# A change to a kernel

A Trainium2 kernel in Tile for eight cores. Each change is traced through the code before it is run; then its result is given, and at the end why.

## The inputs

From the reference program:

~~~python
kernel_name = 'mk_adaln_d2_jaxref_r4_4a64d1'
~~~

The reference program's inputs, by name, type and shape, before any split over the cores:

~~~text
L0_attn_x: bfloat16 [4, 2048, 256]
L0_attn_W_qk: bfloat16 [512, 256]
L0_attn_b_qk: bfloat16 [512]
L0_attn_lepe_w: bfloat16 [256, 1, 3]
L0_attn_lepe_b: bfloat16 [256]
L0_ffn_Win: bfloat16 [256, 64]
L0_ffn_bin_: bfloat16 [64]
L0_ffn_W1: bfloat16 [64, 16]
L0_ffn_b1: bfloat16 [64, 16]
L0_ffn_W2: bfloat16 [64, 16]
L0_ffn_b2: bfloat16 [64]
L0_ffn_Wout: bfloat16 [64, 256]
L0_ffn_bout: bfloat16 [256]
L0_c: bfloat16 [4, 256]
L0_wmod: bfloat16 [256, 1536]
L1_attn_Wq: bfloat16 [256, 256]
L1_attn_Wk: bfloat16 [256, 256]
L1_attn_Wv: bfloat16 [256, 256]
L1_attn_Wp: bfloat16 [256, 256]
L1_attn_bp: bfloat16 [256]
L1_ffn_w_gate: bfloat16 [704, 256]
L1_ffn_w_up: bfloat16 [704, 256]
L1_ffn_w_down: bfloat16 [256, 704]
L1_c: bfloat16 [4, 256]
L1_wmod: bfloat16 [256, 1536]
~~~

## The kernel

This version passes the check below.

~~~python
import concourse.bass as bass
import concourse.tile as tile
from concourse import mybir
from concourse.libnrt import (
    PhysicalAddress,
    get_dma_mask_from_physical,
    logical_to_physical_core_id,
)
from concourse.kernels.custom_comms.operand import DstId, remote_transfer
dt = mybir.dt
AF = mybir.ActivationFunctionType
ALU = mybir.AluOpType
AX = mybir.AxisListType
F32, F32R, BF16, F16, I32 = dt.float32, dt.float32r, dt.bfloat16, dt.float16, dt.int32
NODE = 128
CHIP = [list(range(8))]
SHIFT = 70.0
TWO22 = 1.5 * 4194304.0
def input_shard_spec():
    b = ("core_a", "core_b")
    return {
        "L0_attn_x": (b, "hbm", None),
        "L0_c": (b, None),
        "L1_c": (b, None),
    }
def phys_ids(slot):
    return [logical_to_physical_core_id(lg, slot, trn_type="TRN2") for lg in range(NODE)]
def peer_of(arm, rank_of):
    phys = phys_ids(arm.node_id_4 & 1)
    me_l = phys.index(arm.pa.phys)
    me_r = me_l % 8
    to_r = rank_of(me_r)
    pd = phys[me_l - me_r + to_r]
    mask = get_dma_mask_from_physical(arm.pa.phys, pd)
    pa = PhysicalAddress.from_phys(pd)
    return me_r, DstId(rid=pa.rid, pnc=pa.pnc), mask
def p2p(tc, name, src, dst_of, rank_of, acquire, n_from, nsend=16):
    same = phys_ids(0) == phys_ids(1)
    with tc.collective(replica_groups=CHIP, shared_outs=[acquire], sems=1, stream=name) as cc:
        for arm in tc.SwitchCoreId([mybir.EngineType.Pool], n=NODE if same else 4 * NODE):
            me, to, mask = peer_of(arm, rank_of)
            eng = [e for e in range(16) if mask >> e & 1][:nsend]
            assert len(eng) == nsend, (me, mask)
            cc.remote_dma_fused([
                remote_transfer(
                    dst_ids=[to], dma_engine_mask=sum(1 << e for e in eng),
                    remote_sem=cc.sems[0].sem, src=src, dst=dst_of(me),
                )
            ])
            if n_from(me):
                cc.wait_inc(cc.sems[0], n_from(me) * nsend, acquire=[acquire])
def kernel(tc, ins, outs):
    nc = tc.nc
    V, S, G, T = nc.vector, nc.scalar, nc.gpsimd, nc.tensor
    out = outs[0]
    xin = ins["L0_attn_x"]
    PSUM = bass.MemoryType.PSUM
    NT = 8
    cp_cm = tc.tile_pool(name="const", bufs=1)
    cp = cp_cm.__enter__()
    l0_cm = tc.tile_pool(name="l0", bufs=1)
    l0 = l0_cm.__enter__()
    xb = cp.tile([128, NT, 256], BF16, name="xb")
    for i in range(4):
        nc.sync.dma_start(out=xb[:, 2 * i:2 * i + 2, :], in_=xin[0, 256 * i:256 * (i + 1), :].rearrange("(t p) c -> p t c", p=128))
    wqk0 = l0.tile([128, 4, 256], BF16, name="wqk0")
    nc.scalar.dma_start(out=wqk0[:], in_=ins["L0_attn_W_qk"][:, :].rearrange("(t p) c -> p t c", p=128))
    c2 = l0.tile([2, 2, 128], BF16, name="c2")
    nc.scalar.dma_start(out=c2[0:2, 0, :], in_=ins["L0_c"][0, :].rearrange("(k p) -> k p", p=128))
    nc.scalar.dma_start(out=c2[0:2, 1, :], in_=ins["L1_c"][0, :].rearrange("(k p) -> k p", p=128))
    wm = []
    for l in range(2):
        w = l0.tile([128, 2, 1536], BF16, name=f"wm{l}", tag="wm")
        nc.gpsimd.dma_start(out=w[:], in_=ins[f"L{l}_wmod"][:, :].rearrange("(k p) c -> p k c", p=128))
        wm.append(w)
    wl1 = {}
    for n in ("q", "k", "v", "p"):
        w = l0.tile([128, 2, 256], BF16, name=f"w{n}")
        nc.scalar.dma_start(out=w[:], in_=ins[f"L1_attn_W{n}"][:, :].rearrange("(t p) c -> p t c", p=128))
        wl1[n] = w
    win = l0.tile([128, 2, 64], BF16, name="win")
    nc.scalar.dma_start(out=win[:], in_=ins["L0_ffn_Win"][:, :].rearrange("(k p) m -> p k m", p=128))
    rows = l0.tile([10, 128], BF16, name="rows")
    nc.scalar.dma_start(out=rows[0:4, :], in_=ins["L0_attn_b_qk"][:].rearrange("(k p) -> k p", p=128))
    nc.scalar.dma_start(out=rows[4:6, :], in_=ins["L0_attn_lepe_b"][:].rearrange("(k p) -> k p", p=128))
    nc.scalar.dma_start(out=rows[6:8, :], in_=ins["L0_ffn_bout"][:].rearrange("(k p) -> k p", p=128))
    nc.scalar.dma_start(out=rows[8:10, :], in_=ins["L1_attn_bp"][:].rearrange("(k p) -> k p", p=128))
    lw = l0.tile([128, 2, 3], BF16, name="lw")
    nc.sync.dma_start(out=lw[:], in_=ins["L0_attn_lepe_w"][:, 0, :].rearrange("(k p) t -> p k t", p=128))
    r24 = l0.tile([24, 128], BF16, name="r24")
    for i, n in enumerate(("W1", "b1", "W2")):
        nc.sync.dma_start(out=r24[8 * i:8 * i + 8, :], in_=ins[f"L0_ffn_{n}"][:, :].rearrange("(j m) h -> j (m h)", m=8))
    w1d = l0.tile([128, 16], BF16, name="w1d")
    nc.sync.dma_start(out=w1d[0:64, :], in_=ins["L0_ffn_W1"][:, :])
    nc.sync.dma_start(out=w1d[64:128, :], in_=ins["L0_ffn_W1"][:, :])
    bin2 = l0.tile([128, 1], BF16, name="bin2")
    nc.sync.dma_start(out=bin2[0:64, :], in_=ins["L0_ffn_bin_"][:].rearrange("(p o) -> p o", o=1))
    nc.sync.dma_start(out=bin2[64:128, :], in_=ins["L0_ffn_bin_"][:].rearrange("(p o) -> p o", o=1))
    woutp = l0.tile([128, 256], BF16, name="woutp")
    b2p = l0.tile([128, 1], BF16, name="b2p")
    V.memset(woutp[:], 0.0)
    V.memset(b2p[:], 0.0)
    for c in range(4):
        nc.sync.dma_start(out=woutp[32 * c:32 * c + 16, :], in_=ins["L0_ffn_Wout"][16 * c:16 * c + 16, :])
        nc.sync.dma_start(out=b2p[32 * c:32 * c + 16, :], in_=ins["L0_ffn_b2"][16 * c:16 * c + 16].rearrange("(p o) -> p o", o=1))
    wgu = []
    for n in ("gate", "up"):
        w = cp.tile([128, 6, 256], BF16, name=f"w{n}")
        V.memset(w[:, 5, :], 0.0)
        nc.gpsimd.dma_start(out=w[:, 0:5, :], in_=ins[f"L1_ffn_w_{n}"][0:640, :].rearrange("(t p) c -> p t c", p=128))
        nc.gpsimd.dma_start(out=w[0:64, 5, :], in_=ins[f"L1_ffn_w_{n}"][640:704, :])
        wgu.append(w)
    wdn = cp.tile([128, 2, 704], BF16, name="wdn")
    nc.gpsimd.dma_start(out=wdn[:], in_=ins["L1_ffn_w_down"][:, :].rearrange("(t p) c -> p t c", p=128))
    idf = cp.tile([128, 128], F32, name="idf")
    V.memset(idf[:], 1.0)
    G.affine_select(out=idf[:], in_=idf[:], pattern=[[-1, 128]], compare_op=ALU.is_equal, fill=0.0, base=0, channel_multiplier=1)
    idb = cp.tile([128, 128], BF16, name="idb")
    V.tensor_copy(out=idb[:], in_=idf[:])
    mask8 = cp.tile([128, 8], F32, name="mask8")
    V.memset(mask8[:], 1.0)
    G.affine_select(out=mask8[:], in_=mask8[:], pattern=[[-16, 8]], compare_op=ALU.is_ge, fill=0.0, base=0, channel_multiplier=1)
    G.affine_select(out=mask8[:], in_=mask8[:], pattern=[[16, 8]], compare_op=ALU.is_ge, fill=0.0, base=15, channel_multiplier=-1)
    ones = cp.tile([128, 128], F32, name="ones")
    V.memset(ones[:], 1.0)
    sel = cp.tile([128, 4, 32], F32, name="sel")
    V.memset(sel[:], 1.0)
    G.affine_select(out=sel[:], in_=sel[:], pattern=[[-32, 4], [0, 32]], compare_op=ALU.is_equal, fill=0.0, base=-16, channel_multiplier=1)
    nlo = cp.tile([128, 1], F32, name="nlo")
    V.memset(nlo[:], -1.0)
    G.affine_select(out=nlo[:], in_=nlo[:], pattern=[[0, 1]], compare_op=ALU.is_ge, fill=0.0, base=-64, channel_multiplier=1)
    nshift = cp.tile([128, 1], F32, name="nshift")
    V.memset(nshift[:], -SHIFT)
    par = cp.tile([128, 8, 2], F32, name="par")
    V.memset(par[:], 0.0)
    for i in range(8):
        V.memset(par[:, i, 1 - i % 2:2 - i % 2], 1.0)
    fl = cp.tile([128, 2], F32, name="fl")
    pid = nc.vector.partition_id()
    V.tensor_copy(out=fl[:], in_=par[:, bass.ds(pid, 1), :].rearrange("p a b -> p (a b)"))
    def rsqrt(out_ap, var_ap, pool, n):
        v = pool.tile([128, n], F32, name="rs_v")
        y = pool.tile([128, n], F32, name="rs_y")
        t = pool.tile([128, n], F32, name="rs_t")
        V.tensor_scalar(out=v[:], in0=var_ap, scalar1=1e-5, scalar2=None, op0=ALU.add)
        V.tensor_scalar(out=y[:].bitcast(I32), in0=v[:].bitcast(I32), scalar1=1, scalar2=None, op0=ALU.logical_shift_right)
        V.tensor_scalar(out=y[:].bitcast(I32), in0=y[:].bitcast(I32), scalar1=-1.0, scalar2=float(0x5F3759DF), op0=ALU.mult, op1=ALU.add)
        for it in range(3):
            V.tensor_tensor(out=t[:], in0=y[:], in1=y[:], op=ALU.mult)
            V.tensor_tensor(out=t[:], in0=t[:], in1=v[:], op=ALU.mult)
            V.tensor_scalar(out=t[:], in0=t[:], scalar1=-0.5, scalar2=1.5, op0=ALU.mult, op1=ALU.add)
            V.tensor_tensor(out=out_ap if it == 2 else y[:], in0=y[:], in1=t[:], op=ALU.mult)
    def ln_params(views, pool, P=128):
        n = len(views)
        st = pool.tile([128, n, 6], F32, name="ln_st")
        mv = pool.tile([128, n, 2], F32, name="ln_mv")
        r = pool.tile([128, n], F32, name="ln_r")
        m = pool.tile([128, n], F32, name="ln_m")
        for i, x_ in enumerate(views):
            V.bn_stats(out=st[:, i, :], in_=x_)
            V.bn_aggr(out=mv[:, i, :], in_=st[:, i, :])
        rsqrt(r[:], mv[:, :, 1], pool, n)
        V.scalar_tensor_tensor(out=m[:], in0=mv[:, :, 0], scalar=-1.0, in1=r[:], op0=ALU.mult, op1=ALU.mult)
        return r, m
    def quant(pool, x_, o_, nb, post, tiny=False):
        n = nb * 16
        xv = x_.rearrange("p (b k) -> p b k", k=16)
        am = pool.tile([128, nb], F32, name=f"q_am{nb}")
        V.tensor_reduce(out=am[:], in_=xv, axis=AX.X, op=ALU.max, apply_absolute_value=True)
        V.tensor_scalar(out=am[:], in0=am[:], scalar1=1.0 / 6.0, scalar2=1e-12, op0=ALU.mult, op1=ALU.max)
        inv = pool.tile([128, nb], F32, name=f"q_inv{nb}")
        V.reciprocal(out=inv[:], in_=am[:])
        xn = pool.tile([128, n], F32, name=f"q_xn{nb}", tag="q_xn")
        V.tensor_scalar(out=inv[:], in0=inv[:], scalar1=1.0 - 2.0 ** -23, scalar2=None, op0=ALU.mult)
        V.tensor_tensor(out=xn[:].rearrange("p (b k) -> p b k", k=16), in0=xv, in1=inv[:].unsqueeze(2).to_broadcast([128, nb, 16]), op=ALU.mult)
        mg = pool.tile([128, n], F32, name=f"q_mg{nb}", tag="q_mg")
        V.tensor_scalar(out=mg[:].bitcast(I32), in0=xn[:].bitcast(I32), scalar1=0x7F800000, scalar2=None, op0=ALU.bitwise_and)
        V.tensor_scalar(out=mg[:], in0=mg[:], scalar1=1.0, scalar2=TWO22, op0=ALU.max, op1=ALU.mult)
        V.tensor_tensor(out=xn[:], in0=xn[:], in1=mg[:], op=ALU.add)
        V.tensor_tensor(out=xn[:], in0=xn[:], in1=mg[:], op=ALU.subtract)
        if post != 1.0:
            V.tensor_scalar(out=am[:], in0=am[:], scalar1=post, scalar2=None, op0=ALU.mult)
        V.tensor_tensor(out=o_.rearrange("p (b k) -> p b k", k=16), in0=xn[:].rearrange("p (b k) -> p b k", k=16), in1=am[:].unsqueeze(2).to_broadcast([128, nb, 16]), op=ALU.mult)
    def signclamp(pool, ap, n):
        a = pool.tile([128, n], F32, name=f"sc{n}")
        V.tensor_scalar(out=a[:], in0=ap, scalar1=-1.0, scalar2=None, op0=ALU.mult)
        V.tensor_tensor(out=a[:], in0=a[:], in1=ap, op=ALU.max)
        V.tensor_scalar(out=a[:], in0=a[:], scalar1=0.25, scalar2=None, op0=ALU.max)
        s = pool.tile([128, n], F32, name=f"ss{n}")
        V.tensor_scalar(out=s[:], in0=ap, scalar1=0.0, scalar2=2.0, op0=ALU.is_ge, op1=ALU.mult)
        V.scalar_tensor_tensor(out=ap, in0=s[:], scalar=-1.0, in1=a[:], op0=ALU.add, op1=ALU.mult)
    xres = cp.tile([128, NT, 256], F32, name="xres")
    KT = cp.tile([128, 4, 2048], F16, name="KT")
    VT = cp.tile([128, 16, 16, 17], F32, name="VT")
    G.memset(VT[:, :, :, 16:17], 1.0)
    modB = [cp.tile([128, 6, 256], F32, name=f"modB{l}") for l in range(2)]
    WqP = l0.tile([128, 2, 16, 2, 16], BF16, name="WqP")
    WkP = l0.tile([128, 2, 16, 2, 16], BF16, name="WkP")
    WvT = l0.tile([128, 2, 256], BF16, name="WvT")
    WpT = cp.tile([128, 4, 256], F32, name="WpT")
    QA = cp.tile([128, 4, 1024], F16, name="QA")
    QB = cp.tile([128, 4, 1024], F16, name="QB")
    nlor = cp.tile([128, 1], F32, name="nlor")
    V.tensor_reduce(out=nlor[:], in_=idf[:].rearrange("p (r u d) -> p r u d", u=2, d=16)[:, :, 1, :], axis=AX.XY, op=ALU.add, negate=True)
    w2_cm = tc.tile_pool(name="wk", bufs=2)
    wk = w2_cm.__enter__()
    ps_cm = tc.tile_pool(name="ps", bufs=2, space=PSUM)
    ps = ps_cm.__enter__()
    modC = []
    for l in range(2):
        pc = ps.tile([128, 512], F32, name="pA")
        pcb = pc[:].bitcast(BF16)
        T.transpose(pcb[:, 0:2], c2[0:2, l, :], idb[0:2, 0:2])
        sc = wk.tile([128, 2], F32, name="sc")
        V.tensor_copy(out=sc[:], in_=pcb[:, 0:2])
        th = wk.tile([128, 2], F32, name="th")
        S.activation(th[:], sc[:], AF.Tanh, scale=0.5)
        V.tensor_scalar(out=th[:], in0=th[:], scalar1=1.0, scalar2=0.5, op0=ALU.add, op1=ALU.mult)
        V.tensor_tensor(out=sc[:], in0=sc[:], in1=th[:], op=ALU.mult)
        hl = wk.tile([128, 2, 2], BF16, name="hl")
        V.tensor_copy(out=hl[:, 0, :], in_=sc[:])
        V.tensor_tensor(out=hl[:, 1, :], in0=sc[:], in1=hl[:, 0, :], op=ALU.subtract)
        rep = wk.tile([128, 2, 2, 128], BF16, name="rep")
        V.tensor_copy(out=rep[:], in_=hl[:].unsqueeze(3).to_broadcast([128, 2, 2, 128]))
        for j in range(3):
            pm = ps.tile([128, 512], F32, name="pA")
            n = 0
            for k in range(2):
                for h in range(2):
                    T.matmul(pm[:], rep[:, h, k, :], wm[l][:, k, 512 * j:512 * j + 512], start=(n == 0), stop=(n == 3))
                    n += 1
            S.copy(out=modB[l][:, 2 * j:2 * j + 2, :].rearrange("p a b -> p (a b)"), in_=pm[:])
        for i in (2, 5):
            signclamp(wk, modB[l][:, i, :], 256)
        for i in (1, 4):
            V.tensor_scalar(out=modB[l][:, i, :], in0=modB[l][:, i, :], scalar1=1.0, scalar2=None, op0=ALU.add)
        mc = cp.tile([128, 6, 2], F32, name=f"modC{l}")
        pm = ps.tile([128, 512], F32, name="pA")
        for i in range(6):
            for k in range(2):
                T.transpose(pm[:, 2 * i + k:2 * i + k + 1], modB[l][0:1, i, 128 * k:128 * k + 128], idf[0:1, 0:1])
        V.tensor_copy(out=mc[:].rearrange("p a b -> p (a b)"), in_=pm[:, 0:12])
        modC.append(mc)
    SA, CA, GA, SB, CB, GB = range(6)
    def wtrans(dst_fn, src, nt, eng=None):
        for t in range(nt):
            for k in range(2):
                pw = ps.tile([128, 512], F32, name="pA")
                pwb = pw[:].bitcast(BF16)
                T.transpose(pwb[:, 0:128], src[:, t, 128 * k:128 * k + 128], idb[:])
                dst_fn(k, t, pwb[:, 0:128])
    WqkT = l0.tile([128, 2, 512], F32, name="WqkT")
    wtrans(lambda k, t, p: V.tensor_copy(out=WqkT[:, k, 128 * t:128 * t + 128], in_=p), wqk0, 4)
    pr = ps.tile([128, 512], F32, name="pA")
    prb = pr[:].bitcast(BF16)
    T.transpose(prb[:, 0:10], rows[:], idb[0:10, 0:10])
    T.transpose(prb[:, 16:40], r24[:], idb[0:24, 0:24])
    colC = cp.tile([128, 40], F32, name="colC")
    V.tensor_copy(out=colC[:, 0:10], in_=prb[:, 0:10])
    V.tensor_copy(out=colC[:, 16:40], in_=prb[:, 16:40])
    bkB = l0.tile([128, 256], F32, name="bkB")
    lbB = l0.tile([128, 256], F32, name="lbB")
    boB = l0.tile([128, 256], F32, name="boB")
    bpB = l0.tile([128, 256], F32, name="bpB")
    def rowbcast(dst, i0):
        pb = ps.tile([128, 512], F32, name="pA")
        for k in range(2):
            dg = wk.tile([128, 128], F32, name="dg")
            V.tensor_scalar(out=dg[:], in0=idf[:], scalar1=colC[:, i0 + k:i0 + k + 1], scalar2=None, op0=ALU.mult)
            T.matmul(pb[:, 128 * k:128 * k + 128], ones[:], dg[:], start=True, stop=True)
        V.tensor_copy(out=dst[:], in_=pb[:, 0:256])
    rowbcast(bkB, 2)
    rowbcast(lbB, 4)
    rowbcast(boB, 6)
    rowbcast(bpB, 8)
    V.tensor_tensor(out=lbB[:], in0=lbB[:], in1=modB[0][:, GA, :], op=ALU.mult)
    V.tensor_tensor(out=boB[:], in0=boB[:], in1=modB[0][:, GB, :], op=ALU.mult)
    V.tensor_tensor(out=bpB[:], in0=bpB[:], in1=modB[1][:, GA, :], op=ALU.mult)
    lwf = l0.tile([128, 2, 3], F32, name="lwf")
    V.tensor_tensor(out=lwf[:], in0=lw[:], in1=modC[0][:, GA, :].unsqueeze(2).to_broadcast([128, 2, 3]), op=ALU.mult)
    cdg = l0.tile([128, 2, 3, 128], F32, name="cdg")
    for k in range(2):
        for t in range(3):
            V.tensor_scalar(out=cdg[:, k, t, :], in0=idf[:], scalar1=lwf[:, k, t:t + 1], scalar2=None, op0=ALU.mult)
    winD = l0.tile([128, 2, 2, 64], F32, name="winD")
    V.tensor_copy(out=winD[:], in_=win[:].unsqueeze(2).to_broadcast([128, 2, 2, 64]))
    m64 = wk.tile([128, 64], F32, name="m64")
    V.tensor_tensor(out=m64[:], in0=idf[:, 0:64], in1=idf[:, 64:128], op=ALU.add)
    Wex = l0.tile([128, 64, 16], F32R, name="Wex")
    V.tensor_tensor(out=Wex[:], in0=m64[:].unsqueeze(2).to_broadcast([128, 64, 16]), in1=w1d[:].unsqueeze(1).to_broadcast([128, 64, 16]), op=ALU.mult)
    Wct = l0.tile([128, 8, 32], F32, name="Wct")
    V.memset(Wct[:], 0.0)
    for j in range(8):
        o = 8 * (j % 2)
        V.tensor_scalar(out=Wct[:, j, o:o + 8], in0=mask8[:], scalar1=colC[:, 32 + j:33 + j], scalar2=None, op0=ALU.mult)
    binf = l0.tile([128, 1], F32, name="binf")
    V.tensor_copy(out=binf[:], in_=bin2[:])
    b2f = l0.tile([128, 1], F32, name="b2f")
    V.tensor_copy(out=b2f[:], in_=b2p[:])
    WoG = l0.tile([128, 256], F32, name="WoG")
    V.tensor_tensor(out=WoG[:], in0=woutp[:], in1=modB[0][:, GB, :], op=ALU.mult)
    def dup(w):
        def f(k, t, p):
            V.tensor_copy(out=w[:, k, 8 * t:8 * t + 8, :, :], in_=p.rearrange("p (r d) -> p r d", d=16).unsqueeze(2).to_broadcast([128, 8, 2, 16]))
        return f
    wtrans(dup(WqP), wl1["q"], 2)
    wtrans(dup(WkP), wl1["k"], 2)
    wtrans(lambda k, t, p: V.tensor_copy(out=WvT[:, k, 128 * t:128 * t + 128], in_=p), wl1["v"], 2)
    wpp = l0.tile([128, 2, 16, 32], BF16, name="wpp")
    V.memset(wpp[:], 0.0)
    for t in range(2):
        V.tensor_copy(out=wpp[:, t, :, 0:16], in_=wl1["p"][:, t, :].rearrange("p (r d) -> p r d", d=16))
    for t in range(2):
        for g in range(4):
            pw = ps.tile([128, 512], F32, name="pA")
            pwb = pw[:].bitcast(BF16)
            T.transpose(pwb[:, 0:128], wpp[:, t, 4 * g:4 * g + 4, :].rearrange("p a b -> p (a b)"), idb[:])
            V.tensor_tensor(out=WpT[:, g, 128 * t:128 * t + 128], in0=pwb[:, 0:128], in1=modB[1][:, GA, 128 * t:128 * t + 128], op=ALU.mult)
    hT = l0.tile([128, 2, 1026], F32, name="hT")
    xnr = l0.tile([128, NT, 2, 130], F32, name="xnr")
    V.memset(xnr[:, :, :, 128:130], 1.0)
    r0, m0 = ln_params([xb[:, t, :] for t in range(NT)], wk)
    for t in range(NT):
        V.tensor_scalar(out=xnr[:, t, :, 0:128], in0=xb[:, t, :].rearrange("p (k c) -> p k c", k=2), scalar1=r0[:, t:t + 1], scalar2=m0[:, t:t + 1], op0=ALU.mult, op1=ALU.add)
    def to_chan(dst, src_of, t4, mc, sh, sc_, off):
        for k in range(2):
            pt = ps.tile([128, 512], F32, name="pA")
            for j in range(4):
                T.transpose(pt[:, 128 * j:128 * j + 128], src_of(4 * t4 + j, k), idf[:])
            S.activation(dst[:, k, off + 512 * t4:off + 512 * t4 + 512], pt[:], AF.Identity, scale=mc[:, sc_, k:k + 1], bias=mc[:, sh, k:k + 1])
    for t4 in range(2):
        to_chan(hT, lambda t, k: xnr[:, t, k, 0:128], t4, modC[0], SA, CA, 1)
    kv_ps = [ps.tile([128, 512], F32, name=f"pkv{k}", bufs=1) for k in range(2)]
    for t in range(NT):
        pk = ps.tile([128, 512], F32, name="pA")
        for k in range(2):
            T.matmul(pk[:, 0:256], hT[:, k, 1 + 128 * t:129 + 128 * t], WqkT[:, k, 256:512], start=(k == 0), stop=(k == 1))
        y = wk.tile([128, 256], F32, name="ky")
        V.tensor_tensor(out=y[:], in0=pk[:, 0:256], in1=bkB[:], op=ALU.add)
        e = wk.tile([128, 256], F32, name="ke")
        em = wk.tile([128, 256], F32, name="kem")
        V.tensor_scalar(out=em[:], in0=y[:], scalar1=0.0, scalar2=None, op0=ALU.min)
        S.activation(e[:], em[:], AF.Exp)
        kf = wk.tile([128, 256], F32, name="kf")
        V.scalar_tensor_tensor(out=kf[:], in0=y[:], scalar=0.0, in1=e[:], op0=ALU.max, op1=ALU.add)
        for k in range(2):
            T.matmul(kv_ps[k][:, 0:130], kf[:, 128 * k:128 * k + 128], xnr[:, t, k, :], start=(t == 0), stop=(t == NT - 1))
    snd = l0.tile([128, 2, 132], F32, name="snd")
    for k in range(2):
        V.tensor_copy(out=snd[:, k, 0:130], in_=kv_ps[k][:, 0:130])
        V.tensor_copy(out=snd[:, k, 130:131], in_=hT[:, k, 1024:1025])
        V.tensor_copy(out=snd[:, k, 131:132], in_=hT[:, k, 1:2])
    rcv = cp.tile([128, 2, 132], F32, name="rcv")
    V.memset(rcv[:], 0.0)
    p2p(tc, "kv", snd[:].rearrange("p a b -> p (a b)"), lambda me: rcv[:].rearrange("p a b -> p (a b)"), lambda r: r ^ 1, rcv[:].rearrange("p a b -> p (a b)"), lambda me: 1)
    qT = l0.tile([128, 2, 1024], F32, name="qT")
    for t4 in range(2):
        for m in range(2):
            pq = ps.tile([128, 512], F32, name="pA")
            for k in range(2):
                T.matmul(pq[:], WqkT[:, k, 128 * m:128 * m + 128], hT[:, k, 1 + 512 * t4:513 + 512 * t4], start=(k == 0), stop=(k == 1))
            em = wk.tile([128, 512], F32, name="qem", bufs=1)
            V.tensor_scalar(out=em[:], in0=pq[:], scalar1=colC[:, m:m + 1], scalar2=0.0, op0=ALU.add, op1=ALU.min)
            e = wk.tile([128, 512], F32, name="qe", bufs=1)
            S.activation(e[:], em[:], AF.Exp)
            r = wk.tile([128, 512], F32, name="qr", bufs=1)
            V.tensor_scalar(out=r[:], in0=pq[:], scalar1=colC[:, m:m + 1], scalar2=0.0, op0=ALU.add, op1=ALU.max)
            V.tensor_tensor(out=qT[:, m, 512 * t4:512 * t4 + 512], in0=r[:], in1=e[:], op=ALU.add)
    kvs = l0.tile([128, 2, 130], F32, name="kvs")
    V.tensor_tensor(out=kvs[:], in0=snd[:, :, 0:130], in1=rcv[:, :, 0:130], op=ALU.add)
    for k in range(2):
        V.tensor_scalar(out=hT[:, k, 0:1], in0=rcv[:, k, 130:131], scalar1=fl[:, 0:1], scalar2=None, op0=ALU.mult)
        V.tensor_scalar(out=hT[:, k, 1025:1026], in0=rcv[:, k, 131:132], scalar1=fl[:, 1:2], scalar2=None, op0=ALU.mult)
    kvb = l0.tile([128, 2, 128], F32, name="kvb")
    ksb = l0.tile([128, 2, 8], F32, name="ksb")
    for k in range(2):
        cs = slice(128 * k, 128 * k + 128)
        u = wk.tile([128, 128], F32, name="kvu")
        V.tensor_tensor(out=u[:], in0=kvs[:, k, 0:128], in1=modB[0][:, CA, cs], op=ALU.mult)
        u2 = wk.tile([128, 128], F32, name="kvu2")
        V.scalar_tensor_tensor(out=u2[:], in0=modB[0][:, SA, cs], scalar=kvs[:, k, 128:129], in1=u[:], op0=ALU.mult, op1=ALU.add)
        V.scalar_tensor_tensor(out=u[:], in0=u2[:], scalar=1.0 / 2048.0, in1=modB[0][:, GA, cs], op0=ALU.mult, op1=ALU.mult)
        V.tensor_tensor(out=kvb[:, k, :].rearrange("p (a b) -> p a b", b=16), in0=u[:].rearrange("p (a b) -> p a b", b=16), in1=mask8[:].unsqueeze(2).to_broadcast([128, 8, 16]), op=ALU.mult)
        V.tensor_scalar(out=ksb[:, k, :], in0=mask8[:], scalar1=kvs[:, k, 128:129], scalar2=1.0 / 2048.0, op0=ALU.mult, op1=ALU.mult)
    dn_ps = ps.tile([128, NT, 16], F32, name="pdn", bufs=1)
    zz = l0.tile([128, NT, 16], F32, name="zz")
    for t in range(NT):
        for k in range(2):
            T.matmul(dn_ps[:, t, 8 * k:8 * k + 8], qT[:, k, 128 * t:128 * t + 128], ksb[:, k, :], start=True, stop=True, skip_group_check=True)
    zf = zz[:].rearrange("p a b -> p (a b)")
    V.tensor_scalar(out=zf, in0=dn_ps[:].rearrange("p a b -> p (a b)"), scalar1=1e-6, scalar2=None, op0=ALU.add)
    zr = l0.tile([128, NT, 16], F32, name="zr")
    V.reciprocal(out=zr[:].rearrange("p a b -> p (a b)"), in_=zf)
    for t in range(NT):
        pn = ps.tile([128, 512], F32, name="pA")
        pe = ps.tile([128, 512], F32, name="pB")
        for k in range(2):
            ks = slice(128 * k, 128 * k + 128)
            T.matmul(pn[:, ks], qT[:, k, 128 * t:128 * t + 128], kvb[:, k, :], start=True, stop=True, skip_group_check=True)
            for s in range(3):
                T.matmul(pe[:, ks], hT[:, k, 128 * t + s:128 * t + s + 128], cdg[:, k, s, :], start=(s == 0), stop=(s == 2), skip_group_check=True)
        u = wk.tile([128, 256], F32, name="au")
        V.tensor_tensor(out=u[:].rearrange("p (h d) -> p h d", d=16), in0=pn[:, 0:256].rearrange("p (h d) -> p h d", d=16), in1=zr[:, t, :].unsqueeze(2).to_broadcast([128, 16, 16]), op=ALU.mult)
        V.tensor_tensor(out=u[:], in0=u[:], in1=pe[:, 0:256], op=ALU.add)
        u2 = wk.tile([128, 256], F32, name="au2")
        G.tensor_tensor(out=u2[:], in0=xb[:, t, :], in1=lbB[:], op=ALU.add)
        V.tensor_tensor(out=xres[:, t, :], in0=u[:], in1=u2[:], op=ALU.add)
    def norm_tiles(dstt, views, pool):
        r, m = ln_params(views, pool)
        for i, x_ in enumerate(views):
            V.tensor_scalar(out=dstt[:, i, 0:256], in0=x_, scalar1=r[:, i:i + 1], scalar2=m[:, i:i + 1], op0=ALU.mult, op1=ALU.add)
    fT = l0.tile([128, 2, 1024], F32, name="fT", tag="xnr")
    for t4 in range(2):
        xn = wk.tile([128, 4, 256], F32, name="xn4", bufs=1)
        norm_tiles(xn, [xres[:, 4 * t4 + j, :] for j in range(4)], wk)
        to_chan(fT, lambda t, k, xn=xn: xn[:, t % 4, 128 * k:128 * k + 128], t4, modC[0], SB, CB, 0)
        p_s = ps.tile([128, 512], F32, name="pA")
        for k in range(2):
            T.matmul(p_s[:], winD[:, k, :, :].rearrange("p a b -> p (a b)"), fT[:, k, 512 * t4:512 * t4 + 512], start=(k == 0), stop=(k == 1))
        s2 = wk.tile([128, 512], F32, name="s2", bufs=1)
        V.tensor_scalar(out=s2[:], in0=p_s[:], scalar1=binf[:, 0:1], scalar2=None, op0=ALU.add)
        shi = wk.tile([128, 512], F32R, name="shi", bufs=1)
        V.tensor_copy(out=shi[:], in_=s2[:])
        shl = wk.tile([128, 512], F32R, name="shl", bufs=1)
        V.scalar_tensor_tensor(out=shl[:], in0=shi[:].bitcast(F32), scalar=nlo[:, 0:1], in1=s2[:], op0=ALU.mult, op1=ALU.add)
        pg = ps.tile([128, 512], F32, name="pg", bufs=1)
        hid = []
        for j in range(8):
            px = ps.tile([128, 512], F32, name="pB")
            T.matmul(px[:], Wex[:, 8 * j:8 * j + 8, :].rearrange("p a b -> p (a b)"), shl[:], start=True, stop=True)
            hd = wk.tile([128, 512], F32, name="hid", bufs=3)
            if j % 2 == 0:
                S.activation(hd[:], px[:], AF.Relu, bias=colC[:, 24 + j:25 + j])
            else:
                V.tensor_scalar(out=hd[:], in0=px[:], scalar1=colC[:, 24 + j:25 + j], scalar2=0.0, op0=ALU.add, op1=ALU.max)
            c = j // 2
            T.matmul(pg[32 * c:32 * c + 32, :], Wct[:, j, :], hd[:], start=(j % 2 == 0), stop=(j % 2 == 1), tile_position=(0, 32 * c), skip_group_check=True)
        gs = wk.tile([128, 512], F32, name="gs", bufs=1)
        V.tensor_scalar(out=gs[:], in0=pg[:], scalar1=b2f[:, 0:1], scalar2=None, op0=ALU.add)
        for j in range(4):
            t = 4 * t4 + j
            po = ps.tile([128, 512], F32, name="pA")
            T.matmul(po[:, 0:256], gs[:, 128 * j:128 * j + 128], WoG[:], start=True, stop=True)
            G.tensor_tensor(out=xres[:, t, :], in0=xres[:, t, :], in1=boB[:], op=ALU.add)
            V.tensor_tensor(out=xres[:, t, :], in0=xres[:, t, :], in1=po[:, 0:256], op=ALU.add)
    h1 = l0.tile([128, 2, 2, 2, 512], F16, name="h1", tag="hT")
    h1o = l0.tile([128, 2, 2, 2, 512], F16, name="h1o", tag="qT")
    G.memset(h1o[:].rearrange("p a b c d -> p (a b c d)"), 0.0)
    def flat(ap):
        return ap.rearrange("p a b c -> p (a b c)")
    def hilo_cols(dst, t4, src_of):
        for k in range(2):
            pt = ps.tile([128, 512], F32, name="pA")
            for j in range(4):
                T.transpose(pt[:, 128 * j:128 * j + 128], src_of(4 * t4 + j, k), idf[:])
            sc_, sh = modC[1][:, CA, k:k + 1], modC[1][:, SA, k:k + 1]
            hf = wk.tile([128, 512], F32, name="hf", tag="qe", bufs=1)
            S.activation(hf[:], pt[:], AF.Identity, scale=sc_, bias=sh)
            S.activation(dst[:, t4, 0, k, :], pt[:], AF.Identity, scale=sc_, bias=sh)
            V.tensor_tensor(out=dst[:, t4, 1, k, :], in0=hf[:], in1=dst[:, t4, 0, k, :], op=ALU.subtract)
    def mm4(o, lhs_of, rhs_of):
        n = 0
        for e in range(2):
            for k in range(2):
                T.matmul(o, lhs_of(e, k), rhs_of(e, k), start=(n == 0), stop=(n == 3))
                n += 1
    def projq(t4):
        cs = slice(512 * t4, 512 * t4 + 512)
        for g in range(4):
            pq = ps.tile([128, 512], F32, name="pA")
            mm4(pq[:], lambda e, k: WqP[:, k, 4 * g:4 * g + 4, :, :].rearrange("p a b c -> p (a b c)"), lambda e, k: h1[:, t4, e, k, :])
            S.copy(out=QA[:, g, cs], in_=pq[:])
            V.tensor_tensor(out=QB[:, g, cs], in0=pq[:], in1=QA[:, g, cs], op=ALU.subtract)
    def projk(src, t4, off):
        cs = slice(off + 512 * t4, off + 512 * t4 + 512)
        for g in range(4):
            pq = ps.tile([128, 512], F32, name="pA")
            mm4(pq[:], lambda e, k: WkP[:, k, 4 * g:4 * g + 4, :, :].rearrange("p a b c -> p (a b c)"), lambda e, k: src[:, t4, e, k, :])
            khi = wk.tile([128, 512], F16, name="khi", tag="ke")
            (S.copy if g % 2 else V.tensor_copy)(out=khi[:], in_=pq[:])
            V.scalar_tensor_tensor(out=KT[:, g, cs], in0=khi[:], scalar=nlor[:, 0:1], in1=pq[:], op0=ALU.mult, op1=ALU.add)
    def projv(src, t, off):
        pv_ = ps.tile([128, 512], F32, name="pB")
        ts = slice(128 * (t % 4), 128 * (t % 4) + 128)
        mm4(pv_[:, 0:256], lambda e, k: src[:, t // 4, e, k, ts], lambda e, k: WvT[:, k, :])
        V.tensor_copy(out=VT[:, off + t, :, 0:16], in_=pv_[:, 0:256].rearrange("p (h d) -> p h d", d=16))
    for t4 in range(2):
        xn = wk.tile([128, 4, 256], F32, name="xn4", bufs=1)
        norm_tiles(xn, [xres[:, 4 * t4 + j, :] for j in range(4)], wk)
        hilo_cols(h1, t4, lambda t, k, xn=xn: xn[:, t % 4, 128 * k:128 * k + 128])
    p2p(tc, "h1", h1[:].rearrange("p a b c d -> p (a b c d)"), lambda me: h1o[:].rearrange("p a b c d -> p (a b c d)"), lambda r: r ^ 1, h1o[:].rearrange("p a b c d -> p (a b c d)"), lambda me: 1)
    for t in range(NT):
        G.tensor_tensor(out=xres[:, t, :], in0=xres[:, t, :], in1=bpB[:], op=ALU.add)
    for t4 in range(2):
        projq(t4)
        projk(h1, t4, 0)
    for t in range(NT):
        projv(h1, t, 0)
    for t4 in range(2):
        projk(h1o, t4, 1024)
    for t in range(NT):
        projv(h1o, t, 8)
    ps_cm.__exit__(None, None, None)
    w2_cm.__exit__(None, None, None)
    l0_cm.__exit__(None, None, None)
    CHUNKS = [(256 * i, 256) for i in range(4)]
    NQ = 256
    gp_cm = tc.tile_pool(name="gp", bufs=1)
    gp = gp_cm.__enter__()
    wgT = [gp.tile([128, 2, 704], F32R, name=f"wgT{i}") for i in range(2)]
    wdT = gp.tile([128, 6, 256], BF16, name="wdT")
    gath, oall = [], []
    for c, (q0, nq) in enumerate(CHUNKS):
        gt = gp.tile([128, 8, nq // 128, 256], BF16, name=f"gath{c}")
        G.memset(gt[:], 0.0)
        gath.append(gt)
        oall.append(gp.tile([128, nq // 128, 256], BF16, name=f"oall{c}"))
    w3_cm = tc.tile_pool(name="w3", bufs=1)
    w3 = w3_cm.__enter__()
    def quant_weights(pM):
        for i in range(2):
            for t in range(0, 6, 2):
                q = w3.tile([128, 704], F32, name="wq")
                xf = w3.tile([128, 704], F32, name="th", bufs=2)
                G.tensor_copy(out=xf[:, 0:512], in_=wgu[i][:, t:t + 2, :].rearrange("p a b -> p (a b)"))
                quant(w3, xf[:, 0:512], q[:, 0:512], 32, 1.0)
                yield 2 if t or i else 4
                pw = pM.tile([128, 512], F32, name="pm")
                n = 256 if t < 4 else 192
                for k in range(2):
                    for u in range(2):
                        m = 128 if t + u < 5 else 64
                        T.transpose(pw[:, 256 * k + 128 * u:256 * k + 128 * u + m], q[0:m, 256 * u + 128 * k:256 * u + 128 * k + 128], idf[0:m, 0:m])
                V.tensor_copy(out=wgT[i][:, :, 128 * t:128 * t + n], in_=pw[:].rearrange("p (k c) -> p k c", k=2)[:, :, 0:n])
                yield 1
        for t in range(2):
            q = w3.tile([128, 704], F32, name="wq")
            xf = w3.tile([128, 704], F32, name="th", bufs=2)
            G.tensor_copy(out=xf[:], in_=wdn[:, t, :])
            quant(w3, xf[:], q[:], 44, 1.0)
            yield 3
            for j0 in range(0, 6, 3):
                pw = pM.tile([128, 512], F32, name="pm")
                for j in range(j0, j0 + 3):
                    n = 128 if j < 5 else 64
                    T.transpose(pw[0:n, 128 * (j - j0):128 * (j - j0) + 128], q[:, 128 * j:128 * j + n], idf[:])
                for j in range(j0, j0 + 3):
                    n = 128 if j < 5 else 64
                    V.tensor_tensor(out=wdT[0:n, j, 128 * t:128 * t + 128], in0=pw[0:n, 128 * (j - j0):128 * (j - j0) + 128], in1=modB[1][0:n, GB, 128 * t:128 * t + 128], op=ALU.mult)
                yield 2
    def outproj(c, j, pM):
        t = CHUNKS[c][0] // 128 + j
        po = pM.tile([128, 512], F32, name="pm")
        for g in range(4):
            T.matmul(po[:, 0:256], oT[c % 2][:, g, 128 * j:128 * j + 128], WpT[:, g, :], start=(g == 0), stop=(g == 3))
        V.tensor_tensor(out=xres[:, t, :], in0=xres[:, t, :], in1=po[:, 0:256], op=ALU.add)
    def ffn_norm(c, aff):
        t0 = CHUNKS[c][0] // 128
        r, m = ln_params([xres[:, t0 + j, :] for j in range(2)], w3)
        xqs = []
        for j in range(2):
            hb = w3.tile([128, 256], F32, name="hb", bufs=2)
            V.tensor_scalar(out=hb[:], in0=xres[:, t0 + j, :], scalar1=r[:, j:j + 1], scalar2=m[:, j:j + 1], op0=ALU.mult, op1=ALU.add)
            aff.tensor_tensor(out=hb[:], in0=hb[:], in1=modB[1][:, CB, :], op=ALU.mult)
            aff.tensor_tensor(out=hb[:], in0=hb[:], in1=modB[1][:, SB, :], op=ALU.add)
            xq = w3.tile([128, 256], F32, name="xq", bufs=2)
            quant(w3, hb[:], xq[:], 16, 1.0)
            xqs.append(xq)
        return xqs
    def ffn_xt(xq, pM, evac):
        xqT = w3.tile([128, 2, 128], F32R, name="xqT", bufs=2)
        pt = pM.tile([128, 512], F32, name="pm")
        for k in range(2):
            T.transpose(pt[:, 128 * k:128 * k + 128], xq[:, 128 * k:128 * k + 128], idf[:])
        evac(out=xqT[:].rearrange("p a b -> p (a b)"), in_=pt[:, 0:256])
        return xqT
    def ffn_gu(xqT, th, cs, pM):
        w = cs.stop - cs.start
        pg = pM.tile([128, 512], F32, name="pm")
        for i in range(2):
            for k in range(2):
                T.matmul(pg[:, 256 * i:256 * i + w], xqT[:, k, :], wgT[i][:, k, cs], start=(k == 0), stop=(k == 1), skip_group_check=True)
        S.activation(th[:, cs], pg[:, 0:w], AF.Tanh, scale=0.5)
        V.scalar_tensor_tensor(out=th[:, cs], in0=th[:, cs], scalar=1.0, in1=pg[:, 0:w], op0=ALU.add, op1=ALU.mult)
        V.scalar_tensor_tensor(out=th[:, cs], in0=th[:, cs], scalar=0.5, in1=pg[:, 256:256 + w], op0=ALU.mult, op1=ALU.mult)
    def ffn_ht(hq, pM, evac):
        pb = pM.tile([128, 512], F32, name="pm")
        pbb = pb[:].bitcast(BF16)
        hqT = w3.tile([128, 6, 128], BF16, name="hqT", bufs=2)
        for k in range(6):
            n = 128 if k < 5 else 64
            T.transpose(pbb[0:n, 128 * k:128 * k + 128], hq[:, 128 * k:128 * k + n], idb[:])
        evac(out=hqT[:, 0:5, :].rearrange("p a b -> p (a b)"), in_=pbb[:, 0:640])
        evac(out=hqT[0:64, 5, :], in_=pbb[0:64, 640:768])
        return hqT
    def ffn_down(c, j, hqT, pM):
        pd = pM.tile([128, 512], F32, name="pm")
        for k in range(6):
            n = 128 if k < 5 else 64
            T.matmul(pd[:, 0:256], hqT[0:n, k, :], wdT[0:n, k, :], start=(k == 0), stop=(k == 5))
        V.tensor_tensor(out=oall[c][:, j, :], in0=xres[:, CHUNKS[c][0] // 128 + j, :], in1=pd[:, 0:256], op=ALU.add)
    GU = [slice(0, 256), slice(256, 512), slice(512, 704)]
    def new_th():
        return w3.tile([128, 704], F32, name="th", bufs=2)
    def quant_h(th):
        hq = w3.tile([128, 704], BF16, name="hq", bufs=2)
        quant(w3, th[:], hq[:], 44, 1.0)
        return hq
    def ffn(c, pM, evac, aff):
        for j in range(2):
            outproj(c, j, pM)
            yield 1
        xqs = ffn_norm(c, aff)
        yield 4
        tA = ffn_xt(xqs[0], pM, evac)
        yield 1
        thA = new_th()
        for i in range(2):
            ffn_gu(tA, thA, GU[i], pM)
            yield 2
        tB = ffn_xt(xqs[1], pM, evac)
        yield 1
        ffn_gu(tA, thA, GU[2], pM)
        yield 2
        hA = quant_h(thA)
        thB = new_th()
        for i in range(3):
            ffn_gu(tB, thB, GU[i], pM)
            yield 2
        hB = quant_h(thB)
        hTA = ffn_ht(hA, pM, evac)
        yield 1
        ffn_down(c, 0, hTA, pM)
        yield 3
        hTB = ffn_ht(hB, pM, evac)
        yield 1
        ffn_down(c, 1, hTB, pM)
        yield 1
    def gather(c):
        q0, nq = CHUNKS[c]
        gt = gath[c]
        p2p(tc, f"out{c}", oall[c][:].rearrange("p a b -> p (a b)"), lambda me: gt[:, me, :, :].rearrange("p a b -> p (a b)"), lambda r: 0,
            gt[:].rearrange("p r a b -> p (r a b)"), lambda me: 8 if me == 0 else 0, nsend=2)
        ov = out[:, :, :].rearrange("b (h t p) c -> p b h t c", h=2, p=128)
        t0, nt = q0 // 128, nq // 128
        for r in range(8):
            nc.sync.dma_start(out=ov[:, r // 2, r % 2, t0:t0 + nt, :], in_=gt[:, r, :, :])
    oT = [w3.tile([128, 4, NQ], F32, name=f"oT{i}") for i in range(2)]
    EPE, EACT = mybir.EngineType.PE, mybir.EngineType.Activation
    with tc.tile_pool(name="pS", bufs=3, space=PSUM) as pS, tc.tile_pool(name="pV", bufs=1, space=PSUM) as pV, \
            tc.tile_pool(name="pM", bufs=1, space=PSUM) as pM, tc.tile_pool(name="eb", bufs=6) as eb, \
            tc.manual_schedule(engines={EPE, EACT}):
        PVt = pV.tile([128, 512], F32, name="PVt")
        V.memset(PVt[:], 0.0)
        def scores(c, g, kp):
            qs = slice(CHUNKS[c][0], CHUNKS[c][0] + NQ)
            Ss = [pS.tile([128, 1024], F32, name="Sp") for _ in range(2)]
            for i in range(2):
                kt = 2 * kp + i
                for qq in range(2):
                    for h in range(4):
                        o = 512 * (h % 2) + NQ * i
                        T.matmul(Ss[h // 2][:, o:o + NQ], KT[32 * h:32 * h + 32, g, 128 * kt:128 * kt + 128], (QA, QB)[qq][32 * h:32 * h + 32, g, qs], start=(qq == 0), stop=(qq == 1), tile_position=(32 * h, 0), skip_group_check=True)
            Es = []
            for f in range(2):
                E = eb.tile([128, 1024], F32, name="E")
                S.activation(E[:], Ss[f][:], AF.Exp, scale=0.25, bias=nshift[:, 0:1])
                Es.append(E)
            return Es
        def pv(c, g, kp, Es):
            for i in range(2):
                kt = 2 * kp + i
                for h in range(4):
                    o = 512 * (h % 2) + NQ * i
                    T.matmul(PVt[32 * h:32 * h + 17, 0:NQ], VT[:, kt, 4 * g + h, :], Es[h // 2][:, o:o + NQ], start=(kt == 0), stop=(kt == 15), tile_position=(0, 32 * h), skip_group_check=True)
        def fin(c, g):
            osb = w3.tile([128, NQ], F32, name="osb", bufs=2)
            V.tensor_copy(out=osb[:], in_=PVt[:, 0:NQ])
            rc = w3.tile([128, NQ], F32, name="rc", bufs=2)
            V.tensor_scalar(out=rc[:], in0=osb[:], scalar1=1e-36, scalar2=None, op0=ALU.max)
            V.reciprocal(out=rc[:], in_=rc[:])
            yield 3
            Db = pM.tile([128, 512], F32, name="pm")
            T.matmul(Db[:, 0:NQ], sel[:].rearrange("p a b -> p (a b)"), rc[:], start=True, stop=True)
            V.tensor_tensor(out=oT[c % 2][:, g, :], in0=osb[:], in1=Db[:, 0:NQ], op=ALU.mult)
        jobs = []
        def step():
            for job in list(jobs):
                job[1] -= 1
                if job[1] <= 0:
                    nxt = next(job[0], None)
                    if nxt is None:
                        jobs.remove(job)
                    else:
                        job[1] = nxt
        prev = None
        jobs.append([quant_weights(pM), 0])
        for c in range(4):
            for g in range(4):
                for kp in range(8):
                    step()
                    Es = scores(c, g, kp)
                    if prev is not None:
                        pv(*prev)
                        if prev[2] == 7:
                            jobs.append([fin(prev[0], prev[1]), 0])
                            if prev[1] == 3:
                                jobs.append([ffn(prev[0], pM, V.tensor_copy, G), 5])
                    prev = (c, g, kp, Es)
            if c > 0:
                while len(jobs) > 0:
                    step()
                gather(c - 1)
        pv(*prev)
        for _ in fin(3, 3):
            pass
    with tc.tile_pool(name="pT", bufs=6, space=PSUM) as pT:
        for _ in ffn(3, pT, S.copy, V):
            pass
    gather(3)
    w3_cm.__exit__(None, None, None)
    gp_cm.__exit__(None, None, None)
    cp_cm.__exit__(None, None, None)
~~~

## The check

Each version is built for the chip and then run in the instruction-level simulator with its race detector on. The run must end, and the outputs must be finite and agree with the reference within bounds. A version can fail by a data race, a semaphore race, a deadlock, NaN or inf, wrong values, a read of memory that it has not written, or a refusal by the build. The simulator fills memory that was never written with NaN and refuses most reads of bytes that still belong to an earlier tile. Tile gives a tile its slot at its first write; tiles of one tag take their slots in the order in which the code first writes them, while other ready work may be reordered; a deadlock over slots is found when the kernel is built.

## Change 1, to the kernel above

~~~diff
--- before.py
+++ after.py
@@ -60,7 +60,7 @@
     cp = cp_cm.__enter__()
     l0_cm = tc.tile_pool(name="l0", bufs=1)
     l0 = l0_cm.__enter__()
-    xb = cp.tile([128, NT, 256], BF16, name="xb")
+    xb = l0.tile([128, NT, 256], BF16, name="xb")
     for i in range(4):
         nc.sync.dma_start(out=xb[:, 2 * i:2 * i + 2, :], in_=xin[0, 256 * i:256 * (i + 1), :].rearrange("(t p) c -> p t c", p=128))
     wqk0 = l0.tile([128, 4, 256], BF16, name="wqk0")
@@ -606,7 +606,67 @@
         hq = w3.tile([128, 704], BF16, name="hq", bufs=2)
         quant(w3, th[:], hq[:], 44, 1.0)
         return hq
+    def exact_rows(c, pS, pM, eb):
+        qlo = CHUNKS[c][0]
+        Ss = [pS.tile([128, 1024], F32, name="Sp") for _ in range(2)]
+        tp = pS.tile([128, 1024], F32, name="Sp")
+        acc = pM.tile([128, 512], F32, name="pm")
+        E = eb.tile([128, 1024], F32, name="E")
+        ET = eb.tile([128, 1024], F32, name="E")
+        kg = w3.tile([128, 1024], F32, name="kg")
+        kg16 = kg[:].bitcast(F16)
+        qg = w3.tile([128, 2, 128], F16, name="qg")
+        for t in range(2):
+            ot = w3.tile([128, 4, 4, 32], F32, name="otok")
+            V.memset(ot[:].rearrange("p a b c -> p (a b c)"), 0.0)
+            qs = slice(qlo + 128 * t, qlo + 128 * t + 128)
+            with tc.For_i(0, 4) as g:
+                V.tensor_copy(out=kg16, in_=KT[:, bass.ds(g, 1), :].rearrange("p a b -> p (a b)"))
+                for qq in range(2):
+                    V.tensor_copy(out=qg[:, qq, :], in_=(QA, QB)[qq][:, bass.ds(g, 1), qs].rearrange("p a b -> p (a b)"))
+                for r in range(4):
+                    rs = slice(32 * r, 32 * r + 32)
+                    for kb in range(4):
+                        for qq in range(2):
+                            T.matmul(Ss[kb // 2][:, 512 * (kb % 2):512 * (kb % 2) + 512], qg[rs, qq, :], kg16[rs, 512 * kb:512 * kb + 512], start=(qq == 0), stop=(qq == 1), tile_position=(32 * r, 0), skip_group_check=True)
+                    mx = w3.tile([128, 4], F32, name="fmx")
+                    for f in range(2):
+                        V.tensor_reduce(out=mx[:, f:f + 1], in_=Ss[f][:], axis=AX.X, op=ALU.max)
+                    V.tensor_tensor(out=mx[:, 2:3], in0=mx[:, 0:1], in1=mx[:, 1:2], op=ALU.max)
+                    V.tensor_scalar(out=mx[:, 3:4], in0=mx[:, 2:3], scalar1=-0.25, scalar2=None, op0=ALU.mult)
+                    for f in range(2):
+                        S.activation(E[:], Ss[f][:], AF.Exp, scale=0.25, bias=mx[:, 3:4])
+                        for j in range(8):
+                            T.transpose(tp[:, 128 * j:128 * j + 128], E[:, 128 * j:128 * j + 128], idf[:])
+                        V.tensor_copy(out=ET[:], in_=tp[:])
+                        for j in range(8):
+                            kt = 8 * f + j
+                            T.matmul(acc[:, 0:17], ET[:, 128 * j:128 * j + 128], VT[:, kt, bass.ds(4 * g + r, 1), :].rearrange("p a b -> p (a b)"), start=(kt == 0), stop=(kt == 15))
+                    rr = w3.tile([128, 1], F32, name="frr")
+                    V.reciprocal(out=rr[:], in_=acc[:, 16:17])
+                    V.tensor_scalar(out=ot[:, bass.ds(g, 1), r, 0:16].rearrange("p a b -> p (a b)"), in0=acc[:, 0:16], scalar1=rr[:, 0:1], scalar2=None, op0=ALU.mult)
+            for g in range(4):
+                pt = acc
+                T.transpose(pt[:, 0:128], ot[:, g, :, :].rearrange("p a b -> p (a b)"), idf[:])
+                V.tensor_copy(out=oT[c % 2][:, g, 128 * t:128 * t + 128], in_=pt[:, 0:128])
+    def guard(c, pM):
+        k = chk[c % 2]
+        bad = w3.tile([128, 3], F32, name="bad")
+        V.tensor_reduce(out=bad[:, 0:1], in_=k[:, 0, :], axis=AX.X, op=ALU.max)
+        V.tensor_reduce(out=bad[:, 1:2], in_=k[:, 1, :], axis=AX.X, op=ALU.min)
+        V.tensor_scalar(out=bad[:, 0:1], in0=bad[:, 0:1], scalar1=1e30, scalar2=None, op0=ALU.is_gt)
+        V.tensor_scalar(out=bad[:, 1:2], in0=bad[:, 1:2], scalar1=1e-35, scalar2=None, op0=ALU.is_lt)
+        V.tensor_tensor(out=bad[:, 2:3], in0=bad[:, 0:1], in1=bad[:, 1:2], op=ALU.add)
+        pf = pM.tile([128, 512], F32, name="pm")
+        T.matmul(pf[0:1, 0:1], bad[:, 2:3], ones[:, 0:1], start=True, stop=True)
+        flag = w3.tile([1, 1], I32, name="flag", bufs=2)
+        V.tensor_copy(out=flag[:], in_=pf[0:1, 0:1])
+        rv = nc.values_load(flag[0:1, 0:1], min_val=0, max_val=256)
+        with tc.If(rv > 0):
+            exact_rows(c, *pools)
     def ffn(c, pM, evac, aff):
+        if c < 3:
+            guard(c, pM)
         for j in range(2):
             outproj(c, j, pM)
             yield 1
@@ -646,10 +706,13 @@
         for r in range(8):
             nc.sync.dma_start(out=ov[:, r // 2, r % 2, t0:t0 + nt, :], in_=gt[:, r, :, :])
     oT = [w3.tile([128, 4, NQ], F32, name=f"oT{i}") for i in range(2)]
+    chk = [w3.tile([128, 2, 4], F32, name=f"chk{i}") for i in range(2)]
+    pools = []
     EPE, EACT = mybir.EngineType.PE, mybir.EngineType.Activation
     with tc.tile_pool(name="pS", bufs=3, space=PSUM) as pS, tc.tile_pool(name="pV", bufs=1, space=PSUM) as pV, \
             tc.tile_pool(name="pM", bufs=1, space=PSUM) as pM, tc.tile_pool(name="eb", bufs=6) as eb, \
             tc.manual_schedule(engines={EPE, EACT}):
+        pools.extend([pS, pM, eb])
         PVt = pV.tile([128, 512], F32, name="PVt")
         V.memset(PVt[:], 0.0)
         def scores(c, g, kp):
@@ -683,6 +746,8 @@
             Db = pM.tile([128, 512], F32, name="pm")
             T.matmul(Db[:, 0:NQ], sel[:].rearrange("p a b -> p (a b)"), rc[:], start=True, stop=True)
             V.tensor_tensor(out=oT[c % 2][:, g, :], in0=osb[:], in1=Db[:, 0:NQ], op=ALU.mult)
+            V.tensor_reduce(out=chk[c % 2][:, 0, g:g + 1], in_=Db[:, 0:NQ], axis=AX.X, op=ALU.max)
+            V.tensor_reduce(out=chk[c % 2][:, 1, g:g + 1], in_=Db[:, 0:NQ], axis=AX.X, op=ALU.min)
         jobs = []
         def step():
             for job in list(jobs):
@@ -714,6 +779,7 @@
         pv(*prev)
         for _ in fin(3, 3):
             pass
+        guard(3, pM)
     with tc.tile_pool(name="pT", bufs=6, space=PSUM) as pT:
         for _ in ffn(3, pT, S.copy, V):
             pass
~~~

### Trace

1. Hunks in order.
- `xb` moves from pool `cp` to pool `l0` (4096 bytes a partition).
- New `exact_rows`: three `Sp` tiles, one `pm`, two `E`, new w3 tags `kg`, `qg`, `otok`, `fmx`, `frr`; two `For_i` loops; reads KT, QA, QB, VT; writes `oT`.
- New `guard`: reads `chk`, writes `bad`, `pf` (tag `pm`) and `flag`, loads a register, and opens `tc.If(rv > 0)`.
- `ffn` calls `guard` first for c < 3.
- `chk` (two tiles) and the `pools` list are added, and the list is filled inside the `with`.
- `fin` gains two `tensor_reduce` instructions from `Db` into `chk`.
- `guard(3, pM)` follows the last `fin`.

2. Does anything read `xb` after `l0` closes? Its readers are `ln_params([xb[:, t, :] ...])`, the `xnr` scaling and `G.tensor_tensor(out=u2[:], in0=xb[:, t, :], ...)`. All stand before `l0_cm.__exit__`. While `cp` and `l0` are both open, the total is unchanged. Closed.

3. SBUF in the last phase, bytes per partition.
- cp without xb: wgu 6144, wdn 2816, idf/idb/ones/sel 1792, mask8 and smalls about 112, xres 8192, KT 16384, VT 17408, modB 12288, WpT 4096, QA and QB 16384, modC/colC/nlor/rcv 1316. That is about 86932.
- gp: wgT 11264, wdT 3072, gath 32768, oall 4096, together 51200.
- w3 before: wq 2816, th 5632, q_xn and q_mg 5632, small quant tiles 736, LN about 104, hb/xq/xqT 6144, hq 2816, hqT 3072, osb and rc 4096, oT 8192, together about 39240.
- eb: 6 × 4096 = 24576.
- New: kg 4096, qg 512, otok 2048, and fmx, frr, bad, flag and chk about 104, together 6760.

The sum is 208708. The Trainium skill's SBUF page leaves about 208 KiB usable after the descriptor scratch. About 4,100 bytes remain. Rounding some thirty small tiles up to 32 bytes costs under 1 KiB, so it fits.

4. PSUM: pS holds 3 × 2 banks, pV 1 and pM 1, which is all 8. `exact_rows` adds no tag: `Ss` and `tp` take exactly the three `Sp` slots, and `acc` is the single `pm`.

5. Can the slots deadlock? Take `guard(0)`, run from `step()` before a `scores` call. Every earlier `Sp` tile already has its `S.activation` reader issued, so all three slots come free without later code. The two `E` tiles of `prev` are still live because `pv(*prev)` follows; 2 + 2 ≤ 6. `pf` has its last reader in `V.tensor_copy(out=flag[:], ...)`, before the If, so `acc` can follow it. Inside, `pt = acc` opens no second `pm`. `otok` for t = 1 waits only on the four transposes of t = 0. `fmx` and `frr` are each finished within one r. No cycle is found.

6. Does `fin(c, 3)` finish before `guard(c)`? `jobs.append([fin(...), 0])` and then `[ffn(...), 5]` are added together. Step 1 runs the first part of `fin`, which yields 3, and leaves ffn at 4. At step 4 `fin` reaches 0, runs the `Db` part and ends; ffn is at 1. Step 5 runs `guard`. For c = 3 the final `for _ in fin(3, 3)` runs fully first, and `fin(3, 2)` was finished by the `step()` calls before the scores of g = 3 ended. So g = 0..3 of both `chk` rows are written before `k[:, 0, :]` and `k[:, 1, :]` are read. `chk[0]` for c = 2 is written long after `guard(0)`. Closed for missing writes.

7. What does the flag become? `rc = 1/max(osb, 1e-36)`; `sel` selects only partition 32h+16, the denominator row, so `Db` is 1/D over 32 rows. Rows 17 to 31 of each band come from `V.memset(PVt[:], 0.0)`, giving finite 1e36 times zero. The guard fires for D below 1e-30 or above 1e35, with D the sum of exp(s − 70) over 2048 keys. With all s near zero D is about 8e-28, not flagged. Firing low needs a row's scores to lie near −7 or lower; firing high needs s around 150. Neither is shown for these inputs, so the likely count is 0 and the body is skipped.

8. If it did fire, are the values right? `kg16` is 1024 F32 seen as 2048 F16, matching one group of KT. `qg[rs, qq, :]` against `kg16[rs, ...]` sums the same QA and QB products over 32 rows. The bias is −0.25·max, with the same scale 0.25. `acc` accumulates kt = 0..15 across f = 0 and 1 with one start; the transposes between go to `tp`, in other banks. Column 16 of VT is the ones column. `ot` columns 16 to 31 stay zero, where `wpp` is zero as well. The result agrees mathematically.

9. Bank order in the body: r = 1 writes the `Ss` banks from row tile 32 after r = 0 used row tile 0. The r = 1 matmuls must wait for the Vector reduces and the Exp reads of r = 0, which themselves waited for the r = 0 matmuls. The row tiles therefore cannot overlap.

10. Operand legality. `bad[:, 2:3]` and `ones[:, 0:1]` give `[1,1]` in PSUM. GpSimd gets no PSUM operand. The `chk` reductions read one PSUM tensor each and write SBUF. Row tiles start at 0, 32, 64 and 96. Each matmul output is at most 512 columns, inside one bank. `kg`, `Ss` and `tp` are created outside the loop and first written inside it, and are used again in the second loop; nothing printed forbids that, but the treatment of such slots by the builder is not shown.

11. `Db` now has three Vector readers before the single `pm` slot passes on; they sit on one engine and the release depends on all of them. `oT` is rewritten inside the If, and `outproj` reads it afterwards as a tracked dependency. `gather(c-1)` comes after all jobs drain, so no core skips a remote signal by taking the branch.

12. Weighing: no certain fault appears. The riskiest new access is the conditional body's claim of all three `Sp` slots and `pm` amid the pinned PE and ACT order, closed by the Exp readers and the `flag` copy already issued. The remaining doubt is the build of loops inside the If, either as a refusal or as a slot cycle. The forecast is a pass.

Verdict before the run: it passes the check (chance of passing: 69 in 100).

### Result

The version passed the check.

## Why change 1 passed

A near version deadlocked:

~~~text
concourse.bass_interp.DeadlockException: Deadlock detected!
Tile E_5017 (needed by I-5002, BassTileConditionalBlock from kernel.py::668) is waiting for a slot of tag 'E' (without tag= or offset=, a tile's tag is its name) of pool 'eb' (bufs=6); only 2 of that tag's slots are held (by E_4968, E_4970), but this control-flow block can't start until as many are free as its body uses.
If the tiles on a line above must be live at the same time, raise bufs= for their tag or give some of them another tag.
Core 0, ins I-5554, InstMatmult from kernel.py::555 deadlocked waiting for instruction I-5268, InstTensorCopy from kernel.py::654 to complete in instruction I-5554
[cut]
~~~

From that version to this one (the hunks that bear on the fault; 3 others are left out):

~~~diff
--- before.py
+++ after.py
@@ -609,4 +609,12 @@
     def exact_rows(c, pS, pM, eb):
         qlo = CHUNKS[c][0]
+        Ss = [pS.tile([128, 1024], F32, name="Sp") for _ in range(2)]
+        tp = pS.tile([128, 1024], F32, name="Sp")
+        acc = pM.tile([128, 512], F32, name="pm")
+        E = eb.tile([128, 1024], F32, name="E")
+        ET = eb.tile([128, 1024], F32, name="E")
+        kg = w3.tile([128, 1024], F32, name="kg")
+        kg16 = kg[:].bitcast(F16)
+        qg = w3.tile([128, 2, 128], F16, name="qg")
         for t in range(2):
             ot = w3.tile([128, 4, 4, 32], F32, name="otok")
@@ -614,13 +622,9 @@
             qs = slice(qlo + 128 * t, qlo + 128 * t + 128)
             with tc.For_i(0, 4) as g:
-                kg = eb.tile([128, 1024], F32, name="E")
-                kg16 = kg[:].bitcast(F16)
                 V.tensor_copy(out=kg16, in_=KT[:, bass.ds(g, 1), :].rearrange("p a b -> p (a b)"))
-                qg = w3.tile([128, 2, 128], F16, name="qg")
                 for qq in range(2):
                     V.tensor_copy(out=qg[:, qq, :], in_=(QA, QB)[qq][:, bass.ds(g, 1), qs].rearrange("p a b -> p (a b)"))
                 for r in range(4):
                     rs = slice(32 * r, 32 * r + 32)
-                    Ss = [pS.tile([128, 1024], F32, name="Sp") for _ in range(2)]
                     for kb in range(4):
                         for qq in range(2):
@@ -631,15 +635,8 @@
                     V.tensor_tensor(out=mx[:, 2:3], in0=mx[:, 0:1], in1=mx[:, 1:2], op=ALU.max)
                     V.tensor_scalar(out=mx[:, 3:4], in0=mx[:, 2:3], scalar1=-0.25, scalar2=None, op0=ALU.mult)
-                    acc = pM.tile([128, 512], F32, name="pm")
-                    Es = []
                     for f in range(2):
-                        E = eb.tile([128, 1024], F32, name="E")
                         S.activation(E[:], Ss[f][:], AF.Exp, scale=0.25, bias=mx[:, 3:4])
-                        Es.append(E)
-                    for f in range(2):
-                        tp = pS.tile([128, 1024], F32, name="Sp")
                         for j in range(8):
-                            T.transpose(tp[:, 128 * j:128 * j + 128], Es[f][:, 128 * j:128 * j + 128], idf[:])
-                        ET = eb.tile([128, 1024], F32, name="E")
+                            T.transpose(tp[:, 128 * j:128 * j + 128], E[:, 128 * j:128 * j + 128], idf[:])
                         V.tensor_copy(out=ET[:], in_=tp[:])
                         for j in range(8):
~~~

The fragile place is `with tc.If(rv > 0): exact_rows(c, *pools)`, opened from `step()` while `prev`'s two `E` tiles still wait for `pv(*prev)`. The deciding rule comes from the message: a control-flow block "can't start until as many are free as its body uses".

This version's body makes two `E` tiles, `E` and `ET`, once before the loops. With `bufs=6` and two held, four are free. `kg` sits in `w3` under its own tag. The body's three `Sp` tiles and one `acc` fill their tags, but the earlier `Sp` tiles have their `S.activation` readers already issued and `pf`'s last reader is the `flag` copy, before the If.

In the near version `kg`, and inside the r loop two `E` and two `ET`, all used tag `E`. The message shows only two slots held, by E_4968 and E_4970, likely `prev`'s tiles, so the four free ones were too few. PE is in `manual_schedule`: the block and `outproj` precede `pv(*prev)`, which alone frees those tiles. I-5554, likely `outproj`'s matmul on `oT`, waits for I-5268, likely the `oT` copy inside the block. The cycle closes.

Whether the flag was raised in the run is not shown, so the pass does not confirm the values of the exact path.

On a chip. No chip run of this version is shown, and a pass in the simulator leaves that open.

The trace in hindsight. The forecast was right. Step 5 decided it: it found `prev`'s two live `E` tiles and counted "2 + 2 ≤ 6", the very tag on which the near version stuck. It did not state that a block must find free, before it starts, the slots for the tiles first written in its body.



Recounted: 208708 bytes, about 4,100 left, eight PSUM banks, `guard` at the fifth step. The result settles the doubts in steps 10 and 12: loops inside the If build, and slots created before `For_i` are accepted. Step 7's belief that the flag stays 0 rests on unseen inputs and stays open.

To carry over. When a Tile conditional block is issued while a pinned engine still owes readers of live tiles, count per tag every slot that tiles first written in the block's body take, plus those held tiles, against `bufs`, since the block needs the slots that it takes free before it starts.
